# A change to a kernel

A Trainium2 kernel in raw Bass. Each change is traced through the code before it is run; then its result is given, and at the end why.

## The inputs

The reference program's inputs, by name, type and shape:

~~~text
x: float32 [128, 64, 128]
adj: float32 [64, 64]
L0_gnn_W1: float32 [128, 128]
L0_gnn_b1: float32 [128]
L0_gnn_W2: float32 [128, 128]
L0_gnn_b2: float32 [128]
L0_ffn_Wg: float32 [128, 8]
L0_ffn_bg: float32 [8]
L0_ffn_W1: float32 [8, 128, 512]
L0_ffn_b1: float32 [8, 512]
L0_ffn_W2: float32 [8, 512, 128]
L0_ffn_b2: float32 [8, 128]
L1_gnn_Wg0: float32 [128, 128]
L1_gnn_bg0: float32 [128]
L1_gnn_Wg1: float32 [128, 128]
L1_gnn_bg1: float32 [128]
L1_gnn_Wih: float32 [4, 512, 128]
L1_gnn_Whh: float32 [4, 512, 128]
L1_gnn_bih: float32 [4, 512]
L1_gnn_bhh: float32 [4, 512]
L1_ffn_W1: float32 [128, 512]
L1_ffn_b1: float32 [512]
L1_ffn_Wg: float32 [512, 8]
L1_ffn_bg: float32 [8]
L1_ffn_Wd: float32 [8, 512, 128]
L1_ffn_bd: float32 [8, 128]
~~~

## The kernel

This version passes the check below. Parts that the changes do not touch are left out, as marked.

~~~python
from contextlib import ExitStack
import concourse.bass as bass
from concourse import mybir
F32 = mybir.dt.float32
I32 = mybir.dt.int32
BF16 = mybir.dt.bfloat16
ALU = mybir.AluOpType
ACT = mybir.ActivationFunctionType
AX = mybir.AxisListType
ds = bass.ds
P = 128
N = 64
D = 128
B = 128
TILES = B * N // P
GT = 4
GROUPS = TILES // GT
GC = GT * P
HID = 512
C = HID // P
E = 8
EPS = 1e-5
SKIPS = 4
GATES = 4
FETCHES = GT
# ... lines 26 to 31 stand in the diff
STEPS = N - 2
HALF = N // 2
SECT = 64
PASSES = 3
LEAVES = (0, 10, 20, 27, HALF)
# ... lines 37 to 40 left out
AHEAD = 8
# ... lines 42 to 50 left out
class Chain:
    def __init__(self, eng, sem):
        self.eng, self.sem, self.n = eng, sem, 0
    def __call__(self, ins):
        ins.then_inc(self.sem, 1)
        self.n += 1
        self.eng.wait_ge(self.sem, self.n)
# ... lines 58 to 61 left out
    def need(self, n):
        if n:
            self.eng.wait_ge(self.sem, n)
    def reset(self):
        if self.n:
            self.eng.wait_ge(self.sem, self.n)
            self.eng.sem_inc(self.sem, -self.n)
        self.n = 0
def sweep(eng, step, last=GROUPS):
    for g in range(3):
        step(g, g % 2, g // 2)
    turns = (last - 4) // 2
# ... lines 74 to 81 left out
def spectrum(nc, k, sem, A, loads, x_tok):
    with ExitStack() as own:
        def sb(name, shape, dtype=F32):
            return own.enter_context(nc.sbuf_tensor("h_" + name, shape, dtype))
# ... lines 86 to 120 left out
        ps, ident, ones, BDU, BDUT, BDAT = k.ps, k.ident, k.ones, k.BDU, k.BDUT, k.BDAT
# ... lines 122 to 132 left out
        block = own.enter_context(nc.Block())
        @block.sync
        def _(sp):
            for h in range(2):
                sp.dma_start(A[:, h * N:(h + 1) * N], loads["adj"]).then_inc(s_adj, 16)
            for q in range(4):
                r = slice(q * TILES // 4, (q + 1) * TILES // 4)
                sp.dma_start(k.X[:, r, :], x_tok[:, r, :]).then_inc(s_x, 16)
            for dst, src in loads["rows"](rows, rows2):
                sp.dma_start(dst, src).then_inc(s_rows, 16)
            for dst, src in loads["raw"](raw):
                sp.dma_start(dst, src).then_inc(s_raw, 16)
            sp.wait_ge(s_const, CONSTS)
            for dst, src in loads["rest"]:
                sp.dma_start(dst, src).then_inc(s_load, 16)
            sp.wait_ge(s_load, 16 * len(loads["rest"]))
# ... lines 149 to 662 left out
        last = dve.bn_stats(k.st6[:, ds(g * GT + j, 1), :].rearrange("p a s -> p (a s)"),
                            k.X[:, ds(g * GT + j, 1), :].rearrange("p a d -> p (a d)"))
# ... lines 665 to 671 left out
    link(dve.scalar_tensor_tensor(out=k.va[:, :], in0=k.va[:, :], scalar=0.25, in1=k.vb[:, :],
                                  op0=ALU.mult, op1=ALU.add))
# ... lines 674 to 687 left out
        last = dve.tensor_scalar(k.ZB[u][:, j * P:(j + 1) * P],
                                 k.X[:, ds(g * GT + j, 1), :].rearrange("p a d -> p (a d)"),
                                 k.mean[:, ds(g * GT + j, 1)], k.rstd[:, ds(g * GT + j, 1)],
                                 ALU.subtract, ALU.mult)
    last.then_inc(s_z, 1)
def group_of(buf, g):
    return buf[:, ds(g * GT, GT), :]
# ... lines 695 to 698 left out
def layer_gnn0(nc, k, sem):
    s_stats, mixed, h_ready, dn_done, o_ready, back_done, added = (
        sem("a_" + n) for n in "stats mixed h dn o back added".split())
    MIX, DN, BACK = k.ps[0:2], k.ps[2:4], k.ps[4:6]
    with ExitStack() as own:
        O = [own.enter_context(nc.sbuf_tensor(f"a_O{u}", [P, GC], F32)) for u in range(2)]
        HT = [own.enter_context(nc.sbuf_tensor(f"a_H{u}", [P, GC], F32)) for u in range(2)]
        block = own.enter_context(nc.Block())
        @block.vector
        def _(dve):
            for g in range(GROUPS + 2):
                u = g % 2
                if g < GROUPS:
# ... lines 712 to 714 left out
                    dve.tensor_tensor(O[u][:, :].rearrange("p (t d) -> p t d", d=D),
                                      DN[u][:, :].rearrange("p (t d) -> p t d", d=D),
                                      k.b_g0dn[:, None, :].to_broadcast([P, GT, D]), ALU.add).then_inc(o_ready, 1)
                if 1 <= g <= GROUPS:
                    dve.wait_ge(back_done, g)
                    dve.tensor_tensor(group_of(k.X, g - 1), group_of(k.X, g - 1),
                                      BACK[1 - u][:, :].rearrange("p (t d) -> p t d", d=D), ALU.add).then_inc(added, 1)
# ... lines 722 to 726 left out
        def _(act):
            for g in range(GROUPS):
                u = g % 2
                act.wait_ge(mixed, g + 1)
                if g >= 2:
                    act.wait_ge(dn_done, g - 1)
                act.activation(HT[u][:, :], MIX[u][:, :], ACT.Relu, bias=k.b_g0up[:, :]).then_inc(h_ready, 1)
# ... lines 734 to 758 left out
def pick_first(dve, link, k, scores, tiles, out, m, t):
    link(dve.tensor_reduce(out=m, in_=scores, axis=AX.X, op=ALU.max))
    link(dve.tensor_tensor(t, scores, m[:, :, None].to_broadcast([P, tiles, E]), ALU.is_equal))
    link(dve.tensor_tensor(t, t, k.prio[:, None, :].to_broadcast([P, tiles, E]), ALU.mult))
    top = k.vb[:, 0:tiles]
    link(dve.tensor_reduce(out=top, in_=t, axis=AX.X, op=ALU.max))
# ... lines 765 to 778 stand in the diff
    s_std, s_std_done = sem("b_std"), sem("b_std_done")
    z_ready, turned, turned_sb, logits, logits_sb, s_ex, s_exd = (
        sem("b_z"), sem("b_turned"), sem("b_turned_sb"), sem("b_logits"), sem("b_logits_sb"),
        sem("b_ex"), sem("b_exd"))
    kept = [sem(f"b_kept{u}") for u in range(2)]
    TR, GA = [k.ps[0], k.ps[1]], [k.ps[2], k.ps[3]]
    with ExitStack() as own:
        m1 = own.enter_context(nc.sbuf_tensor("b_m1", [P, TILES], F32))
        m2 = own.enter_context(nc.sbuf_tensor("b_m2", [P, TILES], F32))
        ex = own.enter_context(nc.sbuf_tensor("b_ex", [P, TILES], F32))
        tm = own.enter_context(nc.sbuf_tensor("b_tm", [P, TILES, E], F32))
        block = own.enter_context(nc.Block())
        @block.sync
        def _(sp):
            keep_normalized(sp, k, z, z_ready, kept)
        @block.vector
        def _(dve):
# ... lines 796 to 799 left out
            def step(g, u, r):
                first = isinstance(g, int) and g == 0
                v, before = 1 - u, r - 1 + u
                if not (isinstance(g, int) and g >= GROUPS - 1):
                    if not first:
                        dve.wait_ge(turned, g)
                        dve.wait_ge(kept[v], before * 16 + 16)
                    normalize(dve, k, g + 1, v, z_ready)
                if not first:
                    dve.wait_ge(logits, g)
                    dve.tensor_tensor(group_of(k.LG, g - 1),
                                      GA[v][:, 0:GT * E].rearrange("p (t e) -> p t e", e=E),
                                      k.b_gate0[:, None, :].to_broadcast([P, GT, E]), ALU.add).then_inc(logits_sb, 1)
# ... lines 813 to 825 left out
        def _(act):
            norm_root(act, k, s_std, s_std_done)
            def step(g, u, r):
                if isinstance(g, int) and g == GROUPS:
                    return
                act.wait_ge(turned, g + 1)
                if not (isinstance(g, int) and g < 2):
                    act.wait_ge(logits, g - 1)
                act.activation(k.ZS[u][:, :], TR[u][:, :], ACT.Copy).then_inc(turned_sb, 1)
            sweep(act, step)
            act.wait_ge(s_ex, 1)
            act.activation(ex[:, :], m2[:, :], ACT.Exp).then_inc(s_exd, 1)
        @block.tensor
        def _(pe):
            def step(g, u, r):
                first, end = isinstance(g, int) and g == 0, isinstance(g, int) and g == GROUPS
                v = 1 - u
                if not end:
                    pe.wait_ge(z_ready, g + 1)
                    if not (isinstance(g, int) and g < 2):
                        pe.wait_ge(turned_sb, g - 1)
# ... lines 847 to 849 left out
                    last.then_inc(turned, 1)
                if not first:
                    pe.wait_ge(turned_sb, g)
                    if not (isinstance(g, int) and g < 3):
                        pe.wait_ge(logits_sb, g - 2)
                    for j in range(GT):
                        last = pe.matmul(GA[v][:, j * E:(j + 1) * E], k.ZS[v][:, j * P:(j + 1) * P],
                                         k.w_gate0[:, :], start=True, stop=True)
                    last.then_inc(logits, 1)
            sweep(pe, step)
def gate1(nc, k, sem, z):
# ... lines 861 to 866 stand in the diff
        sc = own.enter_context(nc.sbuf_tensor("j_sc", [P, GC], F32))
        sel = own.enter_context(nc.sbuf_tensor("j_sel", [P, E], F32))
        m = own.enter_context(nc.sbuf_tensor("j_m", [P, TILES], F32))
        tm = own.enter_context(nc.sbuf_tensor("j_tm", [P, TILES, E], F32))
# ... lines 871 to 877 stand in the diff
            norm_scale(dve, k, link, s_std, s_std_done)
            link(dve.tensor_reduce(out=sel[:, :], in_=k.ident[:, :].rearrange("p (c q) -> p q c", c=C)[:, 0:E, :],
                                   axis=AX.X, op=ALU.add))
            link.reset()
            normalize(dve, k, 0, 0, z_ready)
            def step(g, u, r):
                first = isinstance(g, int) and g == 0
                v, before = 1 - u, r - 1 + u
                if not first:
                    dve.wait_ge(scores, g)
                    if not (isinstance(g, int) and g < 2):
                        dve.wait_ge(logits, g - 1)
                    dve.tensor_copy(sc[:, :], SC[:, :]).then_inc(scores_sb, 1)
                if not (isinstance(g, int) and g >= GROUPS - 1):
                    if not first:
                        dve.wait_ge(turned, g)
                        dve.wait_ge(kept[v], before * 16 + 16)
                    normalize(dve, k, g + 1, v, z_ready)
                if not first:
                    dve.wait_ge(logits, g)
                    dve.tensor_tensor(group_of(k.LG, g - 1), GA[:, 0:GT * E].rearrange("p (t e) -> p t e", e=E),
                                      k.b_gate1[:, None, :].to_broadcast([P, GT, E]), ALU.add).then_inc(logits_sb, 1)
# ... lines 900 to 909 left out
        def _(act):
            norm_root(act, k, s_std, s_std_done)
            def step(g, u, r):
                if isinstance(g, int) and g == GROUPS:
                    return
                act.wait_ge(turned, g + 1)
                if not (isinstance(g, int) and g < 2):
                    act.wait_ge(up, (g - 1) * C)
                act.activation(k.ZS[u][:, :], TR[u][:, :], ACT.Copy).then_inc(turned_sb, 1)
                for c in range(C):
                    act.wait_ge(up, g * C + (c + 1))
                    if c == 0 and not (isinstance(g, int) and g < 2):
                        act.wait_ge(scores, g - 1)
                    act.activation(H[u][:, c, :], UP[c][:, :], ACT.Gelu, bias=k.b_up1[:, c:c + 1]).then_inc(gelu, 1)
            sweep(act, step)
            act.wait_ge(s_ex, 1)
            act.activation(tm[:, :, :], k.LG[:, :, :], ACT.Exp).then_inc(s_exd, 1)
        @block.tensor
        def _(pe):
            def step(g, u, r):
                first, end = isinstance(g, int) and g == 0, isinstance(g, int) and g == GROUPS
                v = 1 - u
                if not end:
                    pe.wait_ge(z_ready, g + 1)
                    if not (isinstance(g, int) and g < 2):
                        pe.wait_ge(turned_sb, g - 1)
# ... lines 936 to 938 left out
                    last.then_inc(turned, 1)
                if not first:
                    pe.wait_ge(gelu, g * C)
# ... lines 942 to 947 left out
                if not end:
                    pe.wait_ge(turned_sb, g + 1)
                    for c in range(C):
                        pe.matmul(UP[c][:, :], k.w_up1[:, c * P:(c + 1) * P], k.ZS[u][:, :],
                                  start=True, stop=True).then_inc(up, 1)
                if not first:
                    pe.wait_ge(scores_sb, g)
                    if not (isinstance(g, int) and g < 2):
                        pe.wait_ge(logits_sb, g - 1)
                    for j in range(GT):
                        last = pe.matmul(GA[:, j * E:(j + 1) * E], sc[:, j * P:(j + 1) * P], sel[:, :],
# ... lines 959 to 972 stand in the diff
            return own.enter_context(nc.sbuf_tensor(f"{tag}_{name}", shape, dtype))
        M, tot, S, slot, prod = (mine(x, [P, E, TILES]) for x in ("M", "tot", "S", "slot", "prod"))
        ones = mine("ones", [P, E * TILES])
        cnt, nb, end, off = (mine(x, [P, E]) for x in ("cnt", "nb", "end", "off"))
        fill, steps = mine("fill", [P, E, most]), mine("steps", [P, most])
        te, ef = mine("te", [1, tiles, E]), mine("ef", [1, tiles])
        pos = mine("pos", [P, TILES])
        part = mine("part", [P, TILES], I32)
        before_lo = [mine(f"before_lo{c}", [P, TILES]) for c in range(n)]
        hi = [mine(f"hi{c}", [P, TILES]) for c in range(n)]
        above = [mine(f"above{b}", [P, P]) for b in range(DEEP)]
        summed = mine("summed", [P, cols_])
        ohh = [mine(f"ohh{b}", [P, cols_]) for b in range(DEEP)]
        zero = mine("zero", [P, cols_])
        program = own.enter_context(nc.Block())
        @program.vector
        def _(dve):
            link = Chain(dve, k.ch)
# ... lines 991 to 996 stand in the diff
                dve.tensor_copy(M[:, :, :], by_expert(choices[0])).then_inc(marks, 1)
            link(dve.memset(ones[:, :], 1.0))
            link(dve.tensor_scalar(steps[:, :], k.irow[:, 0:most], float(block), None, ALU.mult))
            dve.wait_ge(counted, 1)
# ... lines 1001 to 1018 left out
            for c in range(n):
# ... lines 1020 to 1027 left out
                link(dve.tensor_copy(hi[c][:, :], part[:, :]))
            link(dve.tensor_tensor(te[:, :, :], k.irow[0:1, 0:tiles, None].to_broadcast([1, tiles, E]),
                                   end[0:1, None, :].to_broadcast([1, tiles, E]), ALU.is_ge))
            link(dve.tensor_reduce(out=ef[:, :], in_=te[:, :, :], axis=AX.X, op=ALU.add))
            link(dve.tensor_scalar(ef[:, :], ef[:, :], float(E - 1), None, ALU.min))
            link(dve.tensor_copy(k.expert[:, 0:tiles], ef[:, :]))
            link.reset()
            dve.sem_inc(placed, 1)
            dve.sem_inc(oh_used, DEEP)
            with dve.Fori(0, TILES * n // DEEP) as i:
# ... lines 1038 to 1050 stand in the diff
            with act.Fori(0, TILES * n // DEEP) as i:
                for b in range(DEEP):
                    t, c = i * (DEEP // n) + b // n, b % n
                    act.wait_ge(oh_used, i * DEEP + (b + 1))
                    act.activation(above[b][:, :], k.irow[:, 0:P], ACT.Sign,
                                   bias=before_lo[c][:, ds(t, 1)]).then_inc(ab_ready, 1)
        @program.tensor
        def _(pe):
            pe.wait_ge(marks, 1)
            pe.matmul(RANK[:, :], k.upper[:, :], M[:, :, :].rearrange("p e t -> p (e t)"), start=True, stop=True)
            pe.matmul(TOT[:, :], k.ones[:, :], M[:, :, :].rearrange("p e t -> p (e t)"),
                      start=True, stop=True).then_inc(counted, 1)
            pe.matmul(LIST[:, 0:cols_], k.ident[:, :], zero[:, :], start=True, stop=False)
            with pe.Fori(0, TILES * n // DEEP) as i:
                for b in range(DEEP):
                    pe.wait_ge(oh_ready, i * DEEP + (b + 1))
                    pe.wait_ge(ab_ready, i * DEEP + (b + 1))
                    pe.matmul(LIST[:, 0:cols_], above[b][:, :], ohh[b][:, :], start=False, stop=False).then_inc(oh_used, 1)
            pe.matmul(LIST[:, 0:cols_], k.ident[:, :], zero[:, :], start=False, stop=True).then_inc(listed, 1)
            pe.wait_ge(s_kept, 1)
            pe.matmul(SEATS[:, 0:cols_], k.jump[:, :], summed[:, :], start=True, stop=True).then_inc(listed, 1)
def experts(nc, k, sem, tag, z, y, slots, w_up_all, w_up, w_dn, b_up, b_dn):
    w_ready, turned, turned_sb, up, gelu, dn, y_ready, copied = (
        sem(f"{tag}_{n}") for n in "w turned turned_sb up gelu dn y copied".split())
    fetched, stored = ([sem(f"{tag}_{n}{u}") for u in range(2)] for n in ("fetched", "stored"))
    TR, UP, Y = k.ps[0:2], [k.ps[2:4], k.ps[4:6]], k.ps[6:8]
    NT, HALVES = slots // SLOT_TILE, SLOT_TILE // P
    yt = rows_of_tiles(y)
    with ExitStack() as own:
        def mine(name, shape, dtype=F32):
            return [own.enter_context(nc.sbuf_tensor(f"{tag}_{name}{u}", shape, dtype)) for u in range(2)]
        idx = [mine(f"idx{h}_", [P, 1], I32) for h in range(HALVES)]
        Z, ZT, ys = mine("Z", [P, HALVES, P]), mine("ZT", [P, SLOT_TILE]), mine("ys", [P, HALVES, D])
        H = mine("H", [P, C, SLOT_TILE])
        w1, b1 = mine("w1", [P, HID]), mine("b1", [P, C])
        block = own.enter_context(nc.Block())
        @block.gpsimd
        def _(pool):
            def step(t, u, r):
                if isinstance(t, int) and t == NT:
                    return
                if not (isinstance(t, int) and t < 2):
                    pool.wait_ge(turned, t - 1)
                for h in range(HALVES):
                    pool.tensor_copy(idx[h][u][:, :], k.sitter[:, ds(t * HALVES + h, 1)]).then_inc(copied, 1)
                pool.wait_ge(copied, HALVES)
                pool.sem_inc(copied, -HALVES)
                for h in range(HALVES):
                    pool.indirect_dma_start(Z[u][:, h, :], None, z,
                                            bass.IndirectOffsetOnAxis(ap=idx[h][u][:, 0:1], axis=0)
                                            ).then_inc(fetched[u], 16)
            sweep(pool, step, NT)
        @block.vector
        def _(dve):
# ... lines 1105 to 1111 left out
            def step(t, u, r):
                first = isinstance(t, int) and t == 0
# ... lines 1114 to 1118 left out
                if not first:
                    v, before = 1 - u, r - 1 + u
                    b2 = b_dn[:, :, :].rearrange("p e d -> p (e d)")
                    kinds = 1 if w_up is not None else HALVES
                    es = [dve.value_load(k.expert[0:1, ds(t * kinds + (h - kinds), 1)], min_val=0, max_val=E - 1)
# ... lines 1124 to 1127 left out
                    wide = HALVES // kinds
# ... lines 1129 to 1135 left out
        def _(act):
            def turn_out(t, u):
                act.wait_ge(turned, t + 1)
                act.activation(ZT[u][:, :], TR[u][:, 0:SLOT_TILE], ACT.Copy).then_inc(turned_sb, 1)
            def step(t, u, r):
                if isinstance(t, int) and t == NT:
                    return
                if isinstance(t, int) and t == 0:
                    turn_out(0, 0)
                for c in range(C):
                    if c % 2 == 0:
                        act.wait_ge(up, t * C + (c + 2))
                    if c == 0 and not (isinstance(t, int) and t < 2):
                        act.wait_ge(dn, t - 1)
                    act.activation(H[u][:, c, :], UP[u][c // 2][:, c % 2 * SLOT_TILE:(c % 2 + 1) * SLOT_TILE],
                                   ACT.Gelu, bias=(b1[u] if w_up is not None else b_up)[:, c:c + 1]).then_inc(gelu, 1)
                if not (isinstance(t, int) and t == NT - 1):
                    turn_out(t + 1, 1 - u)
            sweep(act, step, NT)
        @block.tensor
        def _(pe):
            def turn(t, u, r):
                pe.wait_ge(fetched[u], (r + 1) * (16 * HALVES))
                if not (isinstance(t, int) and t < 2):
                    pe.wait_ge(turned_sb, t - 1)
                for h in range(HALVES):
                    last = pe.transpose(TR[u][:, h * P:(h + 1) * P], Z[u][:, h, :], k.ident[:, :])
                last.then_inc(turned, 1)
            def step(t, u, r):
                first, end = isinstance(t, int) and t == 0, isinstance(t, int) and t == NT
# ... lines 1166 to 1168 left out
                if not end:
                    pe.wait_ge(turned_sb, t + 1)
                    if w_up is not None:
                        pe.wait_ge(w_ready, t + 1)
                    if not (isinstance(t, int) and t < 2):
                        pe.wait_ge(gelu, (t - 1) * C)
                    for c in range(C):
                        pe.matmul(UP[u][c // 2][:, c % 2 * SLOT_TILE:(c % 2 + 1) * SLOT_TILE],
                                  (w1[u] if w_up is not None else w_up_all)[:, c * P:(c + 1) * P], ZT[u][:, :],
                                  start=True, stop=True).then_inc(up, 1)
                if not (isinstance(t, int) and t >= NT - 1):
                    turn(t + 1, v, r + u)
                if not first:
                    kinds = 1 if w_up is not None else HALVES
                    es = [pe.value_load(k.expert[0:1, ds(t * kinds + (h - kinds), 1)], min_val=0, max_val=E - 1)
                          for h in range(kinds)]
                    pe.wait_ge(gelu, t * C)
                    if not (isinstance(t, int) and t < 3):
                        pe.wait_ge(y_ready, t - 2)
                    w2 = w_dn[:, :, :, :].rearrange("p e c d -> p (e c d)")
                    for h in range(HALVES):
                        for c in range(C):
                            last = pe.matmul(Y[v][:, h * D:(h + 1) * D], H[v][:, c, h * P:(h + 1) * P],
                                             w2[:, ds(es[h % kinds] * (C * D) + c * D, D)], start=(c == 0), stop=(c == C - 1))
                    last.then_inc(dn, 1)
            sweep(pe, step, NT)
        @block.sync
        def _(sp):
            def step(t, u, r):
                if isinstance(t, int) and t == NT:
                    return
                sp.wait_ge(y_ready, t + 1)
                sp.dma_start(yt[:, ds(t * HALVES, HALVES), :], ys[u][:, :, :]).then_inc(stored[u], 16)
# ... lines 1202 to 1244 stand in the diff
    link(dve.tensor_scalar(out.bitcast(I32), bits.bitcast(I32), -1.0, SEED, ALU.mult, ALU.add))
    for _ in range(3):
        link(dve.tensor_tensor(t, out, half, ALU.mult))
        link(dve.tensor_tensor(t, t, out, ALU.mult))
        link(dve.scalar_tensor_tensor(out=out, in0=t, scalar=1.5, in1=out, op0=ALU.add, op1=ALU.mult))
def gnn1(nc, k, sem, y):
    (scaled, z_ready, mixed, mixed_sb, up, h_ready, dn, o_ready, mix2, h2, used, fed, gated, cell, tanh_c, hid) = (
        sem("d_" + n) for n in
        "scaled z mixed mixed_sb up h dn o mix2 h2 used fed gated cell tanhc hid".split())
    fetched = [sem(f"d_fetched{b}") for b in range(AHEAD)]
    MIX, UP, DN, MIX2, GATE = [k.ps[0], k.ps[7]], k.ps[1], k.ps[2], k.ps[3], k.ps[4:7]
    USED = [0, 2, 3]
    with ExitStack() as own:
        def pair(name):
            return [own.enter_context(nc.sbuf_tensor(f"d_{name}{u}", [P, GC], F32)) for u in range(2)]
        Y = [[own.enter_context(nc.sbuf_tensor(f"d_Y{b}{f}", [P, D], F32)) for f in range(2)] for b in range(AHEAD)]
# ... lines 1261 to 1263 left out
        block = own.enter_context(nc.Block())
        @block.gpsimd
        def _(pool):
            for n in range(TILES):
                b = n % AHEAD
                if n >= AHEAD:
                    pool.wait_ge(used, n + 1 - AHEAD)
                for f in range(2):
                    pool.indirect_dma_start(Y[b][f][:, :], None, y,
                                            bass.IndirectOffsetOnAxis(ap=k.seat[f][:, n:n + 1], axis=0)
                                            ).then_inc(fetched[b], 16)
        @block.vector
        def _(dve):
            link = Chain(dve, k.ch)
            tt_, ts_, stt = dve.tensor_tensor, dve.tensor_scalar, dve.scalar_tensor_tensor
            def combine(n):
                b = n % AHEAD
                dve.wait_ge(fetched[b], 32 * (n // AHEAD + 1))
                link(stt(out=k.X[:, n, :], in0=Y[b][0][:, :], scalar=k.W1[:, n:n + 1], in1=k.X[:, n, :],
                         op0=ALU.mult, op1=ALU.add))
                stt(out=k.X[:, n, :], in0=Y[b][1][:, :], scalar=k.W2[:, n:n + 1], in1=k.X[:, n, :],
                    op0=ALU.mult, op1=ALU.add).then_inc(used, 1)
            def stats(n):
                dve.wait_ge(used, n + 1)
# ... lines 1288 to 1338 left out
        def _(act):
            def normalized(g):
# ... lines 1341 to 1344 left out
                for j in range(GT):
                    n = g * GT + j
                    last = act.activation(k.ZB[u][:, j * P:(j + 1) * P], k.X[:, n, :], ACT.Identity,
                                          bias=k.mean[:, n:n + 1], scale=k.rstd[:, n:n + 1])
                last.then_inc(z_ready, 1)
            def gate(g):
# ... lines 1351 to 1354 left out
                for n, j in enumerate(USED):
                    last = act.activation(gates[j][u][:, :], GATE[n][:, :], ACT.Tanh if j == 2 else ACT.Sigmoid,
                                          bias=k.b_lstm[:, j:j + 1])
# ... lines 1358 to 1425 left out
    wide, lanes = {2: (4, B), 3: (7, B // 2), 4: (4, B)}[n_skip]
    return wide, lanes, nw // wide * (B // lanes)
def lstm(nc, k, sem):
    fed, gated, cell, tanh_c, hid = sem("e_fed"), sem("e_gated"), sem("e_cell"), sem("e_tanhc"), sem("e_hid")
    with ExitStack() as own:
# ... lines 1431 to 1435 left out
        block = own.enter_context(nc.Block())
# ... lines 1437 to 1450 left out
        def _(pe):
            for p, wide, lanes, pairs, base in plan():
                with pe.Fori(0, pairs) as i:
                    for s in range(p):
                        for u in range(2):
                            n = i * (2 * p) + (base + 2 * s + u)
                            pe.wait_ge(gated, n + 1)
                            used = [0, 2, 3] if s == 0 else [0, 1, 2, 3]
# ... lines 1459 to 1471 left out
        def _(act):
            act.sem_inc(gated, 2)
            for p, wide, lanes, pairs, base in plan():
                with act.Fori(0, pairs) as i:
                    for s in range(p):
                        for u in range(2):
# ... lines 1478 to 1480 left out
                            for j in ([0, 2, 3] if s == 0 else [0, 1, 2, 3]):
                                w = (p - 1) * GATES + j
                                last = act.activation(gates[j][u][:, 0:wide * lanes], k.ps[4 * u + j][:, 0:wide * lanes],
                                                      ACT.Tanh if j == 2 else ACT.Sigmoid,
                                                      bias=k.b_lstm[:, w:w + 1])
# ... lines 1486 to 1518 left out
def add_back(nc, k, sem):
    copied, turned, added, s_stats = sem("f_copied"), sem("f_turned"), sem("f_added"), sem("f_stats")
    with nc.Block() as block:
        @block.scalar
        def _(act):
            def step(g, u, r):
                if isinstance(g, int) and g == GROUPS:
                    return
                if not (isinstance(g, int) and g < 2):
                    act.wait_ge(turned, g - 1)
                act.activation(k.ZS[u][:, :].rearrange("h (b t) -> h b t", t=N),
                               sequences(k.BIG, g).rearrange("h t b -> h b t"), ACT.Copy).then_inc(copied, 1)
            sweep(act, step)
        @block.tensor
        def _(pe):
            def step(g, u, r):
                if isinstance(g, int) and g == GROUPS:
                    return
                pe.wait_ge(copied, g + 1)
                if not (isinstance(g, int) and g < 2):
                    pe.wait_ge(added, g - 1)
                for j in range(GT):
                    c = slice(j * P, (j + 1) * P)
                    last = pe.transpose(k.ps[u][:, c], k.ZS[u][:, c], k.ident[:, :])
                last.then_inc(turned, 1)
            sweep(pe, step)
        @block.vector
        def _(dve):
            def step(g, u, r):
                if isinstance(g, int) and g == GROUPS:
                    return
                dve.wait_ge(turned, g + 1)
                dve.tensor_tensor(group_of(k.X, g), group_of(k.X, g),
                                  k.ps[u][:, :].rearrange("p (t d) -> p t d", d=D), ALU.add).then_inc(added, 1)
                if not (isinstance(g, int) and g < 1):
                    dve.wait_ge(added, g)
                    token_stats(dve, k, g - 1, s_stats)
            sweep(dve, step)
            dve.wait_ge(added, GROUPS)
            token_stats(dve, k, GROUPS - 1, s_stats)
            dve.wait_ge(s_stats, GROUPS)
def gnn_ffn_kernel(nc, x, adj, g0_W1, g0_b1, g0_W2, g0_b2, f0_Wg, f0_bg, f0_W1, f0_b1, f0_W2, f0_b2,
                   g1_W0, g1_b0, g1_W1, g1_b1, Wih, Whh, bih, bhh, f1_W1, f1_b1, f1_Wg, f1_bg, f1_Wd, f1_bd, out):
    x_tok = x.rearrange("b n d -> (b n) d").rearrange("(t p) d -> p t d", p=P)
    out_tok = out.rearrange("b n d -> (b n) d").rearrange("(t p) d -> p t d", p=P)
    with ExitStack() as ctx:
        def sb(name, shape, dtype=F32):
            return ctx.enter_context(nc.sbuf_tensor(name, shape, dtype))
        def sem(name):
            return ctx.enter_context(nc.semaphore(name))
        ps = [ctx.enter_context(nc.psum_tensor(f"ps{i}", [P, GC], F32)) for i in range(8)]
        X = sb("X", [P, TILES, D])
        BIG = sb("BIG", [P, B * N])
        k = Shared()
        k.ps, k.X, k.BIG = ps, X, BIG
# ... lines 1574 to 1576 left out
        k.w_up0 = sb("w_up0", [P, E, HID])
        k.w_dn0 = sb("w_dn0", [P, E, C, D])
        k.w_up1 = sb("w_up1", [P, HID])
        k.w_gate1 = sb("w_gate1", [P, C, P // C])
        k.w_dn1 = sb("w_dn1", [P, E, C, D])
# ... lines 1582 to 1586 left out
        k.b_up1 = k.bias_cols[:, SKIPS * GATES + E * C:BIAS_ROWS - 1]
# ... lines 1588 to 1594 left out
        k.b_dn1 = sb("b_dn1", [P, E, D])
        k.ident = sb("ident", [P, P])
# ... lines 1597 to 1602 left out
        k.irow = sb("irow", [P, IROW])
        k.token = sb("token", [P, TILES])
        k.upper = sb("upper", [P, P])
        k.jump = sb("jump", [P, P])
        k.prio = sb("prio", [P, E])
        k.LG = sb("LG", [P, TILES, E])
        k.K1, k.K2 = sb("K1", [P, TILES, E]), sb("K2", [P, TILES, E])
# ... lines 1610 to 1615 stand in the diff
        k.ZB = [sb(f"ZB{u}", [P, GC]) for u in range(2)]
        k.ZS = [sb(f"ZS{u}", [P, GC]) for u in range(2)]
        A = sb("A", [N, P])
        k.s_load, k.ch = sem("s_load"), sem("ch")
        def everywhere(v):
            return v.rearrange("(o d) -> o d", o=1).to_broadcast([P, v.shape[0]])
# ... lines 1622 to 1633 left out
        def rows_of(rows, rows2):
            n = SKIPS * GATES
            return [(rows[0:n, :], bih.rearrange("s (j q) -> (s j) q", q=P)),
                    (rows2[:, :], bhh.rearrange("s (j q) -> (s j) q", q=P)),
                    (rows[n:n + E * C, :], f0_b1.rearrange("e (c q) -> (e c) q", q=P)),
                    (rows[n + E * C:BIAS_ROWS - 1, :], f1_b1.rearrange("(c q) -> c q", q=P)),
                    (rows[BIAS_ROWS - 1:BIAS_ROWS, :], g0_b1.rearrange("(o q) -> o q", o=1))]
        def raw_of(raw):
            return [(raw[u][:, s * GATES:(s + 1) * GATES, :], w[s].rearrange("(j q) d -> q j d", q=P))
                    for u, w in enumerate((Wih, Whh)) for s in range(SKIPS)]
        early = []
        def early_sem(name):
            early.append(nc.alloc_semaphore(name=name))
            return early[-1]
# ... lines 1648 to 1656 stand in the diff
        experts(nc, k, sem, "c", z0, y0, SLOTS0, None, k.w_up0, k.w_dn0, k.b_up0, k.b_dn0)
        gnn1(nc, k, sem, y0)
# ... lines 1659 to 1667 stand in the diff
        'L1_ffn_bd']
_OUTS = [((128, 64, 128), 'float32')]
def kernel(**inputs):
    import numpy as _np
    import concourse.bacc as _bacc
# ... lines 1673 to 1680 left out
    for i, (shape, dtype) in enumerate(_OUTS):
# ... lines 1682 to 1686 left out
~~~

## The check

Each version is built for the chip and then run in the instruction-level simulator with its race detector on. The run must end, and the outputs must be finite and agree with the reference within bounds. A version can fail by a data race, a semaphore race, a deadlock, NaN or inf, wrong values, a read of memory that it has not written, or a refusal by the build. The simulator fills memory that was never written with NaN and refuses most reads of bytes that still belong to an earlier tile.

## Change 1, to the kernel above

~~~diff
--- before.py
+++ after.py
@@ -26,6 +26,7 @@
 SLOT_TILE = 2 * P
 SLOTS0 = (2 * B * N + E * (SLOT_TILE - 1)) // SLOT_TILE * SLOT_TILE
 SLOTS1 = -(-((B * N + E * (P - 1)) // P * P) // SLOT_TILE) * SLOT_TILE
+ROW = 2 * D + 1
 CONSTS = 11 + E
 IROW = max(SLOTS0 // P, P)
 BIAS_ROWS = SKIPS * GATES + E * C + C + 1
@@ -765,14 +766,18 @@
     link(dve.tensor_tensor(out, t, top[:, :, None].to_broadcast([P, tiles, E]), ALU.is_equal))
 def rows_of_tiles(dram):
     return dram.rearrange("(t p) d -> p t d", p=P)
-def keep_normalized(sp, k, z, z_ready, kept):
+def keep_normalized(sp, k, z, z_ready, kept, beside=None):
     zt = rows_of_tiles(z)
     def step(g, u, r):
         if isinstance(g, int) and g == GROUPS:
             return
         sp.wait_ge(z_ready, g + 1)
-        sp.dma_start(group_of(zt, g), k.ZB[u][:, :].rearrange("p (t d) -> p t d", d=D)).then_inc(kept[u], 16)
+        sp.dma_start(group_of(zt, g)[:, :, 0:D], k.ZB[u][:, :].rearrange("p (t d) -> p t d", d=D)).then_inc(kept[u], 16)
+        if beside is not None:
+            sp.dma_start(group_of(zt, g)[:, :, D:2 * D], group_of(k.X, g)).then_inc(beside, 16)
     sweep(sp, step)
+    if beside is not None:
+        sp.wait_ge(beside, 16 * GROUPS)
     for u in range(2):
         sp.wait_ge(kept[u], 16 * GROUPS // 2)
 def gate0(nc, k, sem, z):
@@ -861,6 +866,7 @@
     s_std, s_std_done, z_ready, turned, turned_sb, up, gelu, scores, scores_sb, logits, logits_sb, s_ex, s_exd = (
         sem(f"j_{n}") for n in "std std_done z turned turned_sb up gelu scores scores_sb logits logits_sb ex exd".split())
     kept = [sem(f"j_kept{u}") for u in range(2)]
+    s_beside = sem("j_beside")
     TR, UP, SC, GA = k.ps[0:2], k.ps[2:6], k.ps[6], k.ps[7]
     with ExitStack() as own:
         H = [own.enter_context(nc.sbuf_tensor(f"j_H{u}", [P, C, GC], F32)) for u in range(2)]
@@ -871,7 +877,7 @@
         block = own.enter_context(nc.Block())
         @block.sync
         def _(sp):
-            keep_normalized(sp, k, z, z_ready, kept)
+            keep_normalized(sp, k, z, z_ready, kept, s_beside)
         @block.vector
         def _(dve):
             link = Chain(dve, k.ch)
@@ -959,14 +965,14 @@
                                          start=True, stop=True)
                     last.then_inc(logits, 1)
             sweep(pe, step)
-def route(nc, k, sem, tag, choices, slots, block):
+def route(nc, k, sem, tag, choices, slots, block, weights_to=None):
     marks, counted, oh_ready, ab_ready, oh_used, listed, placed = (
         sem(f"{tag}_{n}") for n in "marks counted oh ab used listed placed".split())
     n = len(choices)
     cols_, tiles = slots // P, slots // block
     most = B * N // block
     RANK, TOT, LIST, SEATS = k.ps[0], k.ps[1], k.ps[2], k.ps[3]
-    s_kept = sem(f"{tag}_kept")
+    s_kept, s_weights = sem(f"{tag}_kept"), sem(f"{tag}_weights")
     DEEP = 4
     with ExitStack() as own:
         def mine(name, shape, dtype=F32):
@@ -991,6 +997,9 @@
             def by_expert(buf):
                 return buf[:, :, :].rearrange("p t e -> p e t")
             link(dve.memset(zero[:, :], 0.0))
+            name = k.token
+            if weights_to is not None:
+                link(dve.tensor_scalar(k.token[:, :], k.token[:, :], 1.0, None, ALU.add))
             if n == 2:
                 dve.tensor_tensor(M[:, :, :], by_expert(choices[0]), by_expert(choices[1]), ALU.add).then_inc(marks, 1)
             else:
@@ -1038,13 +1047,23 @@
                 for b in range(DEEP):
                     t, c = i * (DEEP // n) + b // n, b % n
                     dve.wait_ge(oh_used, i * DEEP + (b + 1))
-                    dve.tensor_scalar(ohh[b][:, :], k.irow[:, 0:cols_], hi[c][:, ds(t, 1)], k.token[:, ds(t, 1)],
+                    dve.tensor_scalar(ohh[b][:, :], k.irow[:, 0:cols_], hi[c][:, ds(t, 1)], name[:, ds(t, 1)],
                                       ALU.is_equal, ALU.mult).then_inc(oh_ready, 1)
             dve.wait_ge(listed, 1)
             dve.tensor_copy(summed[:, :], LIST[:, 0:cols_]).then_inc(s_kept, 1)
             dve.wait_ge(listed, 2)
-            link(dve.tensor_copy(k.sitter[:, 0:cols_], SEATS[:, 0:cols_]))
+            if weights_to is None:
+                link(dve.tensor_copy(k.sitter[:, 0:cols_], SEATS[:, 0:cols_]))
+            else:
+                link(dve.tensor_scalar(k.home[:, 0:cols_], SEATS[:, 0:cols_], -1.0, None, ALU.add))
+                link(dve.tensor_scalar(k.sitter[:, 0:cols_], k.home[:, 0:cols_], 0, None, ALU.max))
             link.reset()
+        @program.sync
+        def _(sp):
+            if weights_to is not None:
+                at = rows_of_tiles(weights_to)[:, :, 2 * D:ROW].rearrange("p t d -> p (t d)")
+                sp.dma_start(at, k.W1[:, :], allow_slow_non_contiguous=True).then_inc(s_weights, 16)
+                sp.wait_ge(s_weights, 16)
         @program.scalar
         def _(act):
             act.wait_ge(placed, 1)
@@ -1202,43 +1221,141 @@
             sweep(sp, step, NT)
             sp.wait_ge(stored[0], 16 * ((NT + 1) // 2))
             sp.wait_ge(stored[1], 16 * (NT // 2))
-def fetch_rows(pool, k, y, Y, fetched, used, tile_of, turns):
-    for n in range(turns):
-        b = n % FETCHES
-        if n >= FETCHES:
-            pool.wait_ge(used, n + 1 - FETCHES)
-        for f in range(2):
-            t, c = tile_of(n, f)
-            pool.indirect_dma_start(Y[b][f][:, :], None, y,
-                                    bass.IndirectOffsetOnAxis(ap=k.seat[c][:, t:t + 1], axis=0)
-                                    ).then_inc(fetched[b], 16)
-def combine1(nc, k, sem, y, out_tok):
-    used, s_out = (sem(f"v_{n}") for n in "used out".split())
-    fetched = [sem(f"v_fetched{b}") for b in range(FETCHES)]
-    STEPS_ = TILES // 2
+def sweep_four(eng, step, last):
+    for g in range(4):
+        step(g, g)
+    turns = (last - 4) // 4
+    with eng.Fori(0, turns) as i:
+        for j in range(4):
+            step(i * 4 + (4 + j), j)
+    for g in range(4 * turns + 4, last + 1):
+        step(g, g % 4)
+def experts_out(nc, k, sem, zx, out_rows):
+    turned, turned_sb, up, gelu, dn, summed, y_ready = (
+        sem(f"g_{n}") for n in "turned turned_sb up gelu dn summed y".split())
+    fetched = [sem(f"g_fetched{q}") for q in range(4)]
+    stored = [sem(f"g_stored{u}") for u in range(2)]
+    TR, UP, Y = k.ps[0:2], [k.ps[2:4], k.ps[4:6]], k.ps[6:8]
+    NT, HALVES = SLOTS1 // SLOT_TILE, SLOT_TILE // P
     with ExitStack() as own:
-        Y = [[own.enter_context(nc.sbuf_tensor(f"v_Y{u}{f}", [P, D], F32)) for f in range(2)] for u in range(FETCHES)]
+        def mine(name, shape):
+            return [own.enter_context(nc.sbuf_tensor(f"g_{name}{u}", shape, F32)) for u in range(2)]
+        ZT, ys, H = mine("ZT", [P, SLOT_TILE]), mine("ys", [P, HALVES, D]), mine("H", [P, C, SLOT_TILE])
+        spare = k.w_up0[:, :, :].rearrange("p e h -> p (e h)")
+        Z = [[spare[:, (q * HALVES + h) * ROW:(q * HALVES + h + 1) * ROW] for h in range(HALVES)] for q in range(4)]
         block = own.enter_context(nc.Block())
         @block.gpsimd
         def _(pool):
-            fetch_rows(pool, k, y, Y, fetched, used, lambda s, f: (s * 2 + f, 0), STEPS_)
+            def fetch(t):
+                if t >= 4:
+                    pool.wait_ge(y_ready, t - 3)
+                for h in range(HALVES):
+                    n = t * HALVES + h
+                    pool.indirect_dma_start(Z[t % 4][h], None, zx,
+                                            bass.IndirectOffsetOnAxis(ap=k.sitter[:, n:n + 1], axis=0)
+                                            ).then_inc(fetched[t % 4], 16)
+            for t in range(3):
+                fetch(t)
+            for t in range(NT):
+                if t + 3 < NT:
+                    fetch(t + 3)
+                pool.wait_ge(y_ready, t + 1)
+                for h in range(HALVES):
+                    n = t * HALVES + h
+                    pool.indirect_dma_start(out_rows, bass.IndirectOffsetOnAxis(ap=k.home[:, n:n + 1], axis=0),
+                                            ys[t % 2][:, h, :], None, bounds_check=B * N - 1, oob_is_err=False
+                                            ).then_inc(stored[t % 2], 16)
         @block.vector
         def _(dve):
-            with dve.Fori(0, STEPS_ // FETCHES) as i:
-                for b in range(FETCHES):
-                    dve.wait_ge(fetched[b], i * 32 + 32)
-                    for f in range(2):
-                        t = i * (2 * FETCHES) + (2 * b + f)
-                        xt = k.X[:, ds(t, 1), :].rearrange("p a d -> p (a d)")
-                        last = dve.scalar_tensor_tensor(out=xt, in0=Y[b][f][:, :], scalar=k.W1[:, ds(t, 1)],
-                                                        in1=xt, op0=ALU.mult, op1=ALU.add)
-                    last.then_inc(used, 1)
+            def step(t, q):
+                first = isinstance(t, int) and t == 0
+                if first:
+                    return
+                v, w = (q - 1) % 2, (q - 1) % 4
+                b2 = k.b_dn1[:, :, :].rearrange("p e d -> p (e d)")
+                es = [dve.value_load(k.expert[0:1, ds(t * HALVES + (h - HALVES), 1)], min_val=0, max_val=E - 1)
+                      for h in range(HALVES)]
+                dve.wait_ge(dn, t)
+                if not (isinstance(t, int) and t < 3):
+                    dve.wait_ge(stored[v], stored_before(t, q))
+                for h in range(HALVES):
+                    dve.tensor_tensor(ys[v][:, h, :], Y[v][:, h * D:(h + 1) * D], b2[:, ds(es[h] * D, D)],
+                                      ALU.add).then_inc(summed, 1)
+                for h in range(HALVES):
+                    dve.wait_ge(summed, t * HALVES + (h + 1 - HALVES))
+                    last = dve.scalar_tensor_tensor(out=ys[v][:, h, :], in0=ys[v][:, h, :], scalar=Z[w][h][:, 2 * D:ROW],
+                                                    in1=Z[w][h][:, D:2 * D], op0=ALU.mult, op1=ALU.add)
+                last.then_inc(y_ready, 1)
+            def stored_before(t, q):
+                if isinstance(t, int):
+                    return (t - 1) // 2 * 16 * HALVES
+                return t * (8 * HALVES) + (-8 * HALVES if q % 2 else -16 * HALVES)
+            sweep_four(dve, step, NT)
+        @block.scalar
+        def _(act):
+            def turn_out(t, u):
+                act.wait_ge(turned, t + 1)
+                act.activation(ZT[u][:, :], TR[u][:, 0:SLOT_TILE], ACT.Copy).then_inc(turned_sb, 1)
+            def step(t, q):
+                u = q % 2
+                if isinstance(t, int) and t == NT:
+                    return
+                if isinstance(t, int) and t == 0:
+                    turn_out(0, 0)
+                for c in range(C):
+                    if c % 2 == 0:
+                        act.wait_ge(up, t * C + (c + 2))
+                    if c == 0 and not (isinstance(t, int) and t < 2):
+                        act.wait_ge(dn, t - 1)
+                    act.activation(H[u][:, c, :], UP[u][c // 2][:, c % 2 * SLOT_TILE:(c % 2 + 1) * SLOT_TILE],
+                                   ACT.Gelu, bias=k.b_up1[:, c:c + 1]).then_inc(gelu, 1)
+                if not (isinstance(t, int) and t == NT - 1):
+                    turn_out(t + 1, 1 - u)
+            sweep_four(act, step, NT)
+        @block.tensor
+        def _(pe):
+            def turn(t, q, r):
+                pe.wait_ge(fetched[q], r)
+                if not (isinstance(t, int) and t < 2):
+                    pe.wait_ge(turned_sb, t - 1)
+                for h in range(HALVES):
+                    last = pe.transpose(TR[q % 2][:, h * P:(h + 1) * P], Z[q][h][:, 0:D], k.ident[:, :])
+                last.then_inc(turned, 1)
+            def landed(t, q):
+                if isinstance(t, int):
+                    return (t // 4 + 1) * 16 * HALVES
+                return t * (4 * HALVES) + (4 - q) * 4 * HALVES
+            def step(t, q):
+                first, end = isinstance(t, int) and t == 0, isinstance(t, int) and t == NT
+                u, v = q % 2, 1 - q % 2
+                if first:
+                    turn(0, 0, landed(0, 0))
+                if not end:
+                    pe.wait_ge(turned_sb, t + 1)
+                    if not (isinstance(t, int) and t < 2):
+                        pe.wait_ge(gelu, (t - 1) * C)
+                    for c in range(C):
+                        pe.matmul(UP[u][c // 2][:, c % 2 * SLOT_TILE:(c % 2 + 1) * SLOT_TILE],
+                                  k.w_up1[:, c * P:(c + 1) * P], ZT[u][:, :], start=True, stop=True).then_inc(up, 1)
+                if not (isinstance(t, int) and t >= NT - 1):
+                    turn(t + 1, (q + 1) % 4, landed(t + 1, (q + 1) % 4))
+                if not first:
+                    es = [pe.value_load(k.expert[0:1, ds(t * HALVES + (h - HALVES), 1)], min_val=0, max_val=E - 1)
+                          for h in range(HALVES)]
+                    pe.wait_ge(gelu, t * C)
+                    if not (isinstance(t, int) and t < 3):
+                        pe.wait_ge(y_ready, t - 2)
+                    w2 = k.w_dn1[:, :, :, :].rearrange("p e c d -> p (e c d)")
+                    for h in range(HALVES):
+                        for c in range(C):
+                            last = pe.matmul(Y[v][:, h * D:(h + 1) * D], H[v][:, c, h * P:(h + 1) * P],
+                                             w2[:, ds(es[h] * (C * D) + c * D, D)], start=(c == 0), stop=(c == C - 1))
+                    last.then_inc(dn, 1)
+            sweep_four(pe, step, NT)
         @block.sync
         def _(sp):
-            with sp.Fori(0, STEPS_) as s:
-                sp.wait_ge(used, s + 1)
-                sp.dma_start(out_tok[:, ds(s * 2, 2), :], k.X[:, ds(s * 2, 2), :]).then_inc(s_out, 16)
-            sp.wait_ge(s_out, 16 * STEPS_)
+            for u in range(2):
+                sp.wait_ge(stored[u], 16 * HALVES * NT // 2)
 def inverse_root(dve, link, k, v, out, bits, half, t):
     link(dve.tensor_scalar(bits.bitcast(I32), v.bitcast(I32), 1, None, ALU.logical_shift_right))
     link.put(dve.tensor_scalar(half, v, -0.5, None, ALU.mult))
@@ -1610,6 +1727,7 @@
         k.W1, k.W2 = sb("W1", [P, TILES]), sb("W2", [P, TILES])
         k.seat = [sb(f"seat{u}", [P, TILES], I32) for u in range(2)]
         k.sitter = sb("sitter", [P, SLOTS0 // P], I32)
+        k.home = k.w_up0[:, E - 1, 0:SLOTS1 // P].bitcast(I32)
         k.expert = sb("expert", [1, max(SLOTS0 // SLOT_TILE, SLOTS1 // P)], I32)
         k.st6 = sb("st6", [P, TILES, 6])
         k.mean, k.rstd, k.va, k.vb = (sb(n, [P, TILES]) for n in ("mean", "rstd", "va", "vb"))
@@ -1648,9 +1766,8 @@
         spectrum(nc, k, early_sem, A, {"adj": adj, "rows": rows_of, "raw": raw_of, "rest": rest}, x_tok)
         nc.clear_and_free_semaphores(early)
         nc.all_engine_barrier()
-        z0, z1 = (nc.dram_tensor(f"z{u}", (B * N, D), F32, kind="Internal").ap() for u in range(2))
+        z0, z1 = (nc.dram_tensor(f"z{u}", (B * N, wide), F32, kind="Internal").ap() for u, wide in enumerate((D, ROW)))
         y0 = nc.dram_tensor("y0", (SLOTS0, D), F32, kind="Internal").ap()
-        y1 = nc.dram_tensor("y1", (SLOTS1, D), F32, kind="Internal").ap()
         layer_gnn0(nc, k, sem)
         gate0(nc, k, sem, z0)
         route(nc, k, sem, "r", [k.K1, k.K2], SLOTS0, SLOT_TILE)
@@ -1659,9 +1776,8 @@
         lstm(nc, k, sem)
         add_back(nc, k, sem)
         gate1(nc, k, sem, z1)
-        route(nc, k, sem, "t", [k.K1], SLOTS1, P)
-        experts(nc, k, sem, "g", z1, y1, SLOTS1, k.w_up1, None, k.w_dn1, k.b_up1, k.b_dn1)
-        combine1(nc, k, sem, y1, out_tok)
+        route(nc, k, sem, "t", [k.K1], SLOTS1, P, z1)
+        experts_out(nc, k, sem, z1, out.rearrange("b n d -> (b n) d"))
 _INS = ['x', 'adj', 'L0_gnn_W1', 'L0_gnn_b1', 'L0_gnn_W2', 'L0_gnn_b2', 'L0_ffn_Wg', 'L0_ffn_bg', 'L0_ffn_W1',
         'L0_ffn_b1', 'L0_ffn_W2', 'L0_ffn_b2', 'L1_gnn_Wg0', 'L1_gnn_bg0', 'L1_gnn_Wg1', 'L1_gnn_bg1', 'L1_gnn_Wih',
         'L1_gnn_Whh', 'L1_gnn_bih', 'L1_gnn_bhh', 'L1_ffn_W1', 'L1_ffn_b1', 'L1_ffn_Wg', 'L1_ffn_bg', 'L1_ffn_Wd',
~~~

### Trace

1. The hunks, in order.
   - Constants: `ROW = 2 * D + 1` = 257.
   - `keep_normalized`: writes columns 0:D of `z`, and with `beside` also copies `k.X` to columns D:2D, on a second semaphore.
   - `gate1`: new `s_beside`, passed to `keep_normalized`.
   - `route`: new argument `weights_to`, semaphore `s_weights`, `k.token` raised by 1, `name`, writes of `k.home` and `k.sitter`, and a sync program that stores `k.W1` to column 256.
   - `fetch_rows` and `combine1` removed; `sweep_four` and `experts_out` added (PSUM banks 0 to 7, `spare` over `k.w_up0`, semaphores `g_*`).
   - `k.home`: a view of `k.w_up0`.
   - The kernel body: `z1` is 257 wide, `y1` is gone, and the last two calls change.

2. Numbers. SLOTS1: 8192 + 8*127 = 9208, down to a multiple of 128 is 9088, up to a multiple of 256 is 9216. So `cols_` = 72 in route "t", `NT` = 36, `HALVES` = 2. GROUPS = 16.

3. `keep_normalized`. Does the extra DMA disturb `kept`? It does `.then_inc(beside, 16)`, so `dve.wait_ge(kept[v], before * 16 + 16)` still counts only the normalized stores. At the end `sp.wait_ge(beside, 16 * GROUPS)` asks for 256, and 16 DMAs give 256. The Trainium skill's DMA page warns that intermediate values of a shared semaphore say little; only the full total is awaited here. For `gate0`, `z0` is D wide, so `[:, :, 0:D]` is the whole row. `group_of(k.X, g)` is only read in the printed lines of `gate1`. The two stores hit columns 0..127 and 128..255, which are disjoint.

4. `route`. The +1 passes through `link`, so it has finished before `name[:, ds(t, 1)]` is read in the loop. Route "r" ran earlier with the unchanged token. The seat matmul is linear in the token, so an empty seat gives 0 and an occupied one token + 1. `k.home` is then -1 or the token, and `k.sitter` is `max(home, 0)`, which lies within 0..8191. The second instruction reads `k.home` behind `link`. Both run on VectorE, whose one PSUM input (SEATS) is allowed.

5. Storage of `k.home`. It takes elements 7*512 = 3584 to 3655 of a `k.w_up0` row. `Z` takes 4*2*257 = 2056 elements from 0. No overlap. The printed user of `w_up0` as weights is `experts` "c", which runs before.

6. Weight store. `k.W1` goes to column 256, 64 four-byte runs on each of 128 partitions, and `sp.wait_ge(s_weights, 16)` closes it. At 16 engines that is 512 runs each, far under the 65,535 limit. The lines of `gate1` that write `k.W1` are left out. The rearrange `p t d -> p (t d)` has d of size 1; the printed lines do not settle how the builder treats it.

7. Pool in `experts_out`. `fetch(t)` for t >= 4 waits `y_ready >= t - 3`, meaning tile t-4 is combined, the last reader of `Z[t % 4]`. At t = 0 it fetches 3; at t = 1 it fetches 4 with wait 1; at t = 32 it fetches 35 with wait 32. Tiles on slot 0 are 0, 4, ..., 32: nine tiles, so `fetched[0]` ends at 9*32 = 288. The scatter uses `k.home` with `bounds_check=B * N - 1, oob_is_err=False`; how -1 compares is not supported by the Trainium skill, so it stays a risk only.

8. VectorE in `experts_out`. step(t) handles tile t-1. Is `stored_before` right? t = 3: 32. Dynamic t = 4, q = 0: 64 - 32 = 32. t = 5: 80 - 16 = 64. t = 7: 112 - 16 = 96. Each equals 32*((t-1)//2). `summed` waits at t = 1 are 1 and 2, matching the increments. Z was landed before `dn`, through PE's wait on `fetched`. At the end t = 36 is static and does tile 35.

9. `sweep_four(eng, step, NT)` by hand. `turns = (last - 4) // 4` = 32 // 4 = 8. Static steps are 0, 1, 2, 3. The loop runs i = 0..7 with t = 4i + 4 + j, so the last iteration covers 32, 33, 34, 35. The tail is `range(4 * turns + 4, last + 1)` = range(36, 37): only step(36, 0).

10. Is t = 35 guarded on PE? The guard is `if not (isinstance(t, int) and t >= NT - 1): turn(t + 1, (q + 1) % 4, landed(t + 1, (q + 1) % 4))`. Inside the loop t is a loop expression, not an int, so the guard cannot suppress anything: the same instructions run for every i. At i = 7, j = 3 it performs turn(36, 0, ...).

11. The wait there. First the formula at ordinary trips: t' = 5, q' = 1 gives 5*8 + 3*8 = 64, two tiles on slot 1, correct. t' = 8, q' = 0 gives 64 + 32 = 96, correct. At t' = 36, q' = 0 it gives 288 + 32 = 320. `pe.wait_ge(fetched[0], 320)` needs a tenth tile on slot 0. Step 7 gives 288, and pool's `if t + 3 < NT` never fetches tile 36. Nothing else increments `fetched[0]`.

12. Could anything release it? PE stops inside step(35) before the `if not first` part, so `dn` stays at 34 and tile 34's down matmuls never run. VectorE then waits at step(35) for `dn >= 35`. Pool waits for `y_ready >= 35` at its trip t = 34. ScalarE meets the same hole: its `if not (isinstance(t, int) and t == NT - 1)` is also blind at dynamic 35, so `turn_out(36, 0)` waits `turned >= 37`, which PE never reaches. Sync waits `stored[u] >= 16 * HALVES * NT // 2` = 576 and never gets it. No engine can move.

13. Does the older `sweep` share this? Its `turns` is (36-4)//2 = 16 with three static heads; its loop lines are left out, so that comparison is not used. The verdict rests on steps 9 to 12 alone.

14. Weighing. The -1 index and the size-1 rearrange are possible difficulties that the printed lines do not decide. The wait for 320 against a maximum of 288 is certain on every schedule, because tile 35 falls in the dynamic loop, where the last-tile guards cannot act. The forecast is a hang in `experts_out`, with PE waiting on `fetched[0]` for a tile that does not exist.

Verdict before the run: it deadlocks (chance of passing: 3 in 100).

### Result

The version deadlocked.

~~~text
DeadlockException: Deadlock detected!
simulate(): machine quiescent with 6 timeline(s) still parked — deadlock:
  The program has branches, so an instruction said to be still to come may never run.
  Core 0: PE is stuck at I-14137 (EventSemaphore, just before kernel.py:1322): g_fetched0 (Sem206) is 288 and must be >= 320. Everything found on this core that adds to it has run; PL I-12932 (DMACopy, kernel.py:1254) is the last in program order.
  Core 0: SP is stuck at I-14313 (EventSemaphore): g_stored0 (Sem210) is 544 and must be >= 576. PL I-12992 (DMACopy, kernel.py:1265) would add 16, but comes 1 instruction after I-12991, where PL is stuck; 1 more instruction would add to it.
  Core 0: ACT is stuck at I-13514 (Activation, kernel.py:1298): g_turned (Sem199) is 36 and must be >= 37. PE I-13813 (Matmult, kernel.py:1322) adds 1 on each pass of its loop, and PE is stuck in that loop at I-14137; 3 more instructions would add to it.
  Core 0: PL is stuck at I-12991 (RegisterMove, just before kernel.py:1265): g_y (Sem205) is 34 and must be >= 35. DVE I-13181 (TensorScalarPtr, kernel.py:1286) adds 1 on each pass of its loop, and DVE is stuck in that loop at I-14566; 4 more instructions would add to it.
  Core 0: DVE is stuck at I-14566 (FusedRegOps, just before kernel.py:1282): g_dn (Sem203) is 34 and must be >= 35. PE I-13907 (Matmult, kernel.py:1351) adds 1 on each pass of its loop, and PE is stuck in that loop at I-14137; 4 more instructions would add to it.
~~~

## Trying a fix

Steps 9 to 12 found this fault: PE's `g_fetched0` at 288 against 320 is the in-loop `turn(36, 0, ...)`, and ACT's `g_turned` at 36 against 37 is `turn_out(36, 0)`. `sweep_four` has to leave tile 35 to its tail, where the guards act.

~~~diff
--- before.py
+++ after.py
@@ -1223,11 +1223,11 @@
             sp.wait_ge(stored[1], 16 * (NT // 2))
 def sweep_four(eng, step, last):
-    for g in range(4):
+    for g in range(3):
         step(g, g)
     turns = (last - 4) // 4
     with eng.Fori(0, turns) as i:
         for j in range(4):
-            step(i * 4 + (4 + j), j)
-    for g in range(4 * turns + 4, last + 1):
+            step(i * 4 + (3 + j), (3 + j) % 4)
+    for g in range(4 * turns + 3, last + 1):
         step(g, g % 4)
 def experts_out(nc, k, sem, zx, out_rows):
~~~

The eight turns now cover steps 3 to 34, and steps 35 and 36 are static, so neither tile 36 request is emitted. Step 3 becomes dynamic: `stored_before` gives 32 and `landed(4, 0)` gives 64, as before; at step 34 they give 512 and 288, both reachable. The number of emitted steps stays nine. The remaining risk is a value fault that the deadlock hid, such as the scatter index -1 or the weight column, which no comparison has tested yet. Chance of passing: 88 in 100.

The patched version passed the check.

The run confirms the cure (the patched version was not run on a chip): the look-ahead for tile 36 is no longer emitted, and the outputs agree with the reference, which settles in the simulator the value risks the forecast named. The patch adds no wait and gives up no fetch depth or other part of the change. Its three changed lines belong to one shift of the loop and were tested only together.

## Why change 1 failed

The deciding rule is in the code: a Python guard is evaluated once, when the loop body is written, so it cannot single out the last trip of a `Fori`. Before the change these tiles went through `sweep`, likely with its last steps static too; its loop lines are left out. A chip would hang as well; the Trainium skill's page on debugging hangs names unsatisfiable semaphore waits as a usual cause (not run on a chip).

The trace in hindsight. The forecast was right, and the cause it gave is the one the message reports. Steps 9 to 11 decided it, and step 12's chain holds on all counts.

The patched version keeps the -1 index with `oob_is_err=False` and the size-1 rearrange, which step 14 left open; the checker accepts both. That settles nothing about the chip. Step 6 noted that the lines of `gate1` that write `k.W1` are left out; the patched version's outputs agree with the reference, so the stored weights are right in the simulator.

To carry over. When a pipelined sweep with a look-ahead is unrolled by a new factor, compute which trips fall in the dynamic loop, and check that every trip whose `isinstance(t, int)` guard must suppress work, the last tile above all, is issued with a Python integer.
